# A change to a kernel

A Trainium2 kernel in raw Bass. Each change is traced through the code before it is run; then its result is given, and at the end why.

## The inputs

From the reference program:

~~~python
kernel_name = 'mk_flamingo_gated_d1_seqx_r4_1efb4c'
~~~

The reference program's inputs, by name, type and shape:

~~~text
x: float32 [8, 256, 512]
ctx_512: float32 [8, 256, 128]
g_xattn: float32 [1]
g_ffn: float32 [1]
L0_xattn_q_norm_w: float32 [512]
L0_xattn_k_norm_w: float32 [128]
L0_xattn_w_out: float32 [512, 512]
L0_ffn_A: float32 [64, 16, 512]
L0_ffn_B: float32 [64, 512, 16]
L0_ffn_W: float32 [512, 512]
L0_ffn_bias: float32 [512]
~~~

## The kernel

This version passes the check below. Parts that the changes do not touch are left out, as marked.

~~~python
import numpy as np
import concourse.bass as bass
from concourse import mybir
from contextlib import ExitStack
F32 = mybir.dt.float32
F32R = mybir.dt.float32r
BF16 = mybir.dt.bfloat16
ALU = mybir.AluOpType
ACT = mybir.ActivationFunctionType
AX = mybir.AxisListType
P = 128
BATCHES, SEQ, DIM = 8, 256, 512
TILES = SEQ // P
HEADS, KV = 16, 4
HD = DIM // HEADS
GROUP = HEADS // KV
CTX = KV * HD
CHUNKS = DIM // P
ADAPTERS, RANK, TOPK = 64, 16, 4
PER_CHUNK = P // RANK
ROUTES = ADAPTERS // PER_CHUNK
EPS = 1e-5
SCALE = HD ** -0.5
NEG = -1e30
LOWEST = -3.0e38
SHIFT_ROW = 3 * HD
CONST_COLS = {}
# ... lines 28 to 32 left out
N_CONST = _at
N_KEPT = CONST_COLS["mask"][1]
BANKS = 6
def _unit_order():
    u = [("F", "yT", 0), ("F", "yT", 1)]
    for v in range(4):
        u += [("A", "scores", 4 * v + k) for k in range(4)] + [("F", "vecs", v)]
    u += [("A", "maxT", 0), ("F", "ssq", 0), ("F", "normT", 0)]
    u += [("A", "st", n) for n in range(4)]
    u += [("F", "maskT", 0)] + [("A", "st", n) for n in range(4, 6)]
    u += [("F", "spread", v) for v in range(4)] + [("A", "st", n) for n in range(6, 12)]
    u += [("A", "pv", 0), ("A", "pv", 1), ("N", "qkT", 0), ("N", "qkT", 1), ("N", "qkT", 2), ("F", "vsum", 0)]
    u += [("A", "pv", 2), ("A", "pv", 3), ("A", "proj", 0), ("A", "proj", 1)]
    return u
UNITS = _unit_order()
PLACE = {(kind, n): at for at, (_, kind, n) in enumerate(UNITS)}
def bank_of(kind, n):
    return PLACE[(kind, n)] % BANKS
def held_before(kind, n, here, before):
    at = PLACE[(kind, n)]
    for k in range(at - 1, -1, -1):
        if k % BANKS == at % BANKS and UNITS[k][0] in here:
            return (*UNITS[k], 0)
    for k in range(len(UNITS) - 1, -1, -1):
        if k % BANKS == at % BANKS and UNITS[k][0] in before:
            return (*UNITS[k], 1)
    return None
def build(nc, a):
    ctx = ExitStack()
    with ctx:
        def sb(name, shape, dt=F32):
            return ctx.enter_context(nc.sbuf_tensor(name, [P, *shape], dt))
        def sem(name):
            return ctx.enter_context(nc.semaphore(name))
        arena = (nc.sbuf_base + 31) // 32 * 32
        probs0 = sb("probs0", [KV, GROUP * P])
        probs1 = sb("probs1", [KV, 2, GROUP * P])
# ... lines 70 to 81 left out
        x_res = sb("x_res", [TILES, DIM])
# ... lines 83 to 99 left out
        roped = sb("roped", [TILES, DIM])
# ... lines 101 to 129 left out
        v_hi = sb("v_hi", [SEQ], F32R)
        v_lo = sb("v_lo", [SEQ], F32R)
        qw_b = vecs[:, 4:6, :].rearrange("p a b -> p (a b)")
        kw_b = vecs[:, 6, 0:CTX]
        trig = ssqT[:, 0:2 * TILES * HD]
        stage = [x_out[:, :, :].rearrange("p a b -> p (a b)"),
                 spread[:, :, :].rearrange("p a b -> p (a b)").bitcast(F32),
                 *(nc.alloc_sbuf_tensor_at(f"in_yT_{k}", [P, PIECE], F32, offset=y_arena + 4 * PIECE * k)[:, :]
                   for k in range(2)),
                 *(probs1[:, g, :, :].rearrange("p k c -> p (k c)") for g in range(1, KV))]
        banks = [ctx.enter_context(nc.psum_tensor(f"bank{k}", [P, 512], F32)) for k in range(BANKS)]
        acc = [ctx.enter_context(nc.psum_tensor(f"acc{t}", [P, 512], F32)) for t in range(TILES)]
        def bank(kind, n):
            return banks[bank_of(kind, n)]
        PER = dict(
            x_loaded=16, ctx_loaded=16, values_loaded=16, res_loaded=16, stacked0=96, stacked1=96, stacked2=96, stacked3=96, shift_stacked=32,
            x_out_free=32,
            yT_done=2, scores_done=16, vecs_done=4, ssq_done=1, maxT_done=1, normT_done=1, st_done=12,
            maskT_done=1, spread_done=4, pv_done=4, vsum_done=1, qkT_done=3, proj_done=2, acc_done=2,
# ... lines 149 to 154 left out
        ONCE = ("const_loaded", "trig_loaded", "expand_loaded", "vectors_loaded", "gates_loaded", "w_hi_done",
                "w_lo_by_pool", "w_lo_by_dve", *(f"w{s}_loaded" for s in range(len(stage))), "tables", "gated", "constants", "expand_ready", "fills", "exponents")
        S = {k: sem(k) for k in (*PER, *ONCE)}
        def wait(eng, name, batch, done=None):
            eng.wait_ge(S[name], PER[name] * batch + (PER[name] if done is None else done))
        def settled_wait(eng, name, batch, done=None):
            value = PER[name] * batch + (PER[name] if done is None else done)
            if not isinstance(batch, int):
                value = eng.compute_val(value)
                eng.wait_ge(S[name], 1)
            eng.wait_ge(S[name], value)
        def split_lo(eng, c):
            s = c % len(stage)
            eng.wait_ge(S["w_hi_done"], c + 1)
            ins = eng.tensor_tensor(w_part(w_lo, c), stage[s], w_part(w_hi, c).bitcast(F32), ALU.subtract)
            if c == X_OUT_LAST:
                ins.then_inc(S["x_out_free"], 32)
            else:
                ins.then_inc(S["w_lo_by_pool" if c in LO_BY_POOL else "w_lo_by_dve"], 1)
        def wait_split(eng, c):
            if c == X_OUT_LAST:
                eng.wait_ge(S["x_out_free"], 32)
            elif c in LO_BY_POOL:
                eng.wait_ge(S["w_lo_by_pool"], LO_BY_POOL.index(c) + 1)
            else:
                eng.wait_ge(S["w_lo_by_dve"], LO_BY_DVE.index(c) + 1)
        def wait_all_split(eng):
            eng.wait_ge(S["x_out_free"], 32)
            eng.wait_ge(S["w_lo_by_pool"], len(LO_BY_POOL) - 1)
            eng.wait_ge(S["w_lo_by_dve"], len(LO_BY_DVE))
        READ = {"yT": lambda n: ("yT_lo_ready", n + 1), "scores": lambda n: ("maxed", 2 * n + 2),
                "vecs": lambda n: ("vecs_ready", n + 1), "ssq": lambda n: ("ssqT_ready", 1),
                "maxT": lambda n: ("minus_ready", 1), "normT": lambda n: ("norms_taken", 1),
                "st": lambda n: ("exp_done", n + 1), "maskT": lambda n: ("chosenT_ready", 1),
                "spread": lambda n: ("spread_ready", n + 1),
                "pv": lambda n: (("sums_taken", "quotient_ready")[n % 2], n // 2 + 1),
                "vsum": lambda n: ("v_lo_ready", 1), "qkT": lambda n: ("qk_lo_ready", n + 1),
                "proj": lambda n: ("x1_ready", n + 1)}
        AHEAD = {"A": 0, "F": -1, "N": 1}
        def tile_of(u):
            return (u, 0, 0) if u < KV else ((u - KV) // 2, 1 - (u - KV) % 2, 1)
        def chain(eng, name, batch):
            count = [0]
            def did(ins, last=False):
                count[0] += 1
                assert count[0] <= PER[name]
                ins.then_inc(S[name], 1)
            def settle():
                wait(eng, name, batch, count[0])
            return did, settle
        def halves(ap, s):
            return ap.rearrange("p (g n s d) -> p g n s d", g=KV, s=2, d=HD // 2)[:, :, :, s, :]
        def run(eng, step):
            step(-1, "NX", "")
            step(0, "ANX", "N")
            with eng.Fori(1, BATCHES - 2) as i:
                step(i, "FANX", "AN")
            step(BATCHES - 2, "FAN", "FAN")
            step(BATCHES - 1, "FA", "FAN")
            step(BATCHES, "F", "FA")
        block = ctx.enter_context(nc.Block())
        @block.sync
        def _(sp):
            def load_values(b):
                sp.dma_start(values[:, :, :], a["ctx"][b].rearrange("(t p) c -> p t c", p=P)
                             ).then_inc(S["values_loaded"], 16)
            def load_res(b):
                sp.dma_start(x_res[:, :, :], a["x"][b].rearrange("(t p) c -> p t c", p=P)
                             ).then_inc(S["res_loaded"], 16)
            def step(i, here, before):
                if here == "NX":
                    sp.dma_start(trig, a["const"][:, CONST_COLS["cos"][0]:CONST_COLS["sin"][1]]
                                 ).then_inc(S["trig_loaded"], 16)
                    sp.dma_start(qw_b, a["qw"].broadcast_to([P, DIM])).then_inc(S["vectors_loaded"], 16)
                    sp.dma_start(kw_b, a["kw"].broadcast_to([P, CTX])).then_inc(S["vectors_loaded"], 16)
                    sp.dma_start(const[:, :], a["const"][:, 0:N_KEPT]).then_inc(S["const_loaded"], 16)
                    sp.dma_start(gates[:, 0:1], a["g_x"].broadcast_to([P, 1])).then_inc(S["gates_loaded"], 16)
                    sp.dma_start(gates[:, 1:2], a["g_f"].broadcast_to([P, 1])).then_inc(S["gates_loaded"], 16)
                    sp.dma_start(gated_bias[:, :], a["bias"].broadcast_to([P, DIM])).then_inc(S["gates_loaded"], 16)
                    sp.dma_start(expand_f, a["const"][:, slice(*CONST_COLS["expand"])]
                                 ).then_inc(S["expand_loaded"], 16)
                if "A" in here:
                    if "A" in before:
                        wait(sp, "pv_done", i - 1)
                    load_values(i)
                    if "F" in here:
                        wait(sp, "biased", i - 1)
                        wait(sp, "y_ready", i - 1)
                    load_res(i)
                    wait(sp, "minus_ready", i)
                    for t in range(TILES):
                        sp.dma_start(q_stack[SHIFT_ROW:SHIFT_ROW + 1, :, t * P:(t + 1) * P].bitcast(F32),
                                     minus_max[t * HEADS:(t + 1) * HEADS, :]).then_inc(S["shift_stacked"], 16)
                if "N" in here:
                    wait(sp, "qk_lo_ready", i + 1)
                    for g in range(KV):
                        rows = slice(g * HD, (g + 1) * HD)
                        for part, (qs, ks) in enumerate(((q_hi, k_hi), (q_lo, k_hi), (q_hi, k_lo))):
                            to = slice(part * HD, (part + 1) * HD)
                            sp.dma_start(q_stack[to, g * GROUP:(g + 1) * GROUP, :].bitcast(F32), qs[rows]
                                         ).then_inc(S[f"stacked{g}"], 16)
                            sp.dma_start(k_stack[to, g, :].bitcast(F32), ks[rows]).then_inc(S[f"stacked{g}"], 16)
                if "F" in here:
                    for t in range(TILES):
                        wait(sp, "out_ready", i - 1, t + 1)
                        sp.dma_start(a["out"][i - 1][t * P:(t + 1) * P, :], x_out[:, t, :]
                                     ).then_inc(S["x_out_free"], 16)
            run(sp, step)
            wait(sp, "x_out_free", BATCHES)
        @block.tensor
        def _(pe):
            def step(i, here, before):
                def take(kind, n, implied=None):
                    held = held_before(kind, n, here, before)
                    if held:
                        stage_, k, m, ago = held
                        name, count = READ[k](m)
                        if name != implied:
                            wait(pe, name, i + AHEAD[stage_] - ago, count)
                    return bank(kind, n)
                def products(out, terms, name, first=True, last=True):
                    for k, (l, r) in enumerate(terms):
                        ins = nc.tensor.matmul(out, l, r, start=(first and k == 0),
                                               stop=(last and k == len(terms) - 1), skip_group_check=True)
                    if name:
                        ins.then_inc(S[name], 1)
                f, n = i - 1, i + 1
                def y_transposed(t):
                    wait(pe, "y_ready", f, t + 1)
                    ps = take("yT", t)
                    for c in range(CHUNKS):
                        ins = nc.tensor.transpose(ps[:, c * P:(c + 1) * P], scratch[:, t, c * P:(c + 1) * P], ident)
                    ins.then_inc(S["yT_done"], 1)
                def scores(u):
                    if u in (0, 2, 4, 6):
                        wait(pe, f"stacked{u // 2}", i)
                    ps = take("scores", u)
                    t = u // (HEADS // 2)
                    for k in range(2):
                        h = 2 * (u % (HEADS // 2)) + k
                        ins = nc.tensor.matmul(ps[:, k * SEQ:(k + 1) * SEQ],
                                               q_stack[0:SHIFT_ROW, h, t * P:(t + 1) * P],
                                               k_stack[0:SHIFT_ROW, h // GROUP, :], start=True, stop=True)
                    ins.then_inc(S["scores_done"], 1)
                def adapter_vecs(v):
                    if v == 0:
                        wait(pe, "yT_hi_ready", f)
                    ps = take("vecs", v)
                    for k in range(2):
# ... lines 304 to 308 left out
                        if v == 0 and k == 0:
                            wait(pe, "yT_lo_ready", f)
                        products(out, terms[2 * CHUNKS:], "vecs_done" if k else None, first=False)
                def squared_norms():
                    wait(pe, "squared", f)
                    ps = take("ssq", 0)
                    for parity in range(2):
                        for q in range(4):
                            ins = nc.tensor.matmul(ps[q * HD:(q + 1) * HD, 0:SEQ],
                                                   pick[:, parity * HD:(parity + 1) * HD],
                                                   squares[:, 2 * q + parity, :], start=(parity == 0),
                                                   stop=(parity == 1), skip_group_check=True)
                    ins.then_inc(S["ssq_done"], 1)
                def norms_transposed():
                    wait(pe, "ssqT_ready", f)
                    ps = take("normT", 0)
                    for t in range(TILES):
                        ins = nc.tensor.transpose(ps[:, t * P:(t + 1) * P], ssqT[:, t * P:(t + 1) * P], ident)
                    ins.then_inc(S["normT_done"], 1)
                def maxima_transposed():
                    wait(pe, "maxed", i)
                    ps = take("maxT", 0)
                    nc.tensor.transpose(ps[0:TILES * HEADS, 0:P], maxima[:, :], ident).then_inc(S["maxT_done"], 1)
                def base(t, start, end):
                    if start == end:
                        return
                    toks = slice(t * P, (t + 1) * P)
                    terms = [(y[:, c, toks], w[:, c, :]) for y, w in
                             ((yT_hi, w_hi["w"]), (yT_lo, w_hi["w"]), (yT_hi, w_lo["w"])) for c in range(CHUNKS)]
                    products(acc[t][:, :], terms[start:end], None, first=(start == 0), last=False)
                def scores_T(u):
                    if u == 0:
                        wait(pe, "shift_stacked", i)
                    ps = take("st", u)
                    g, kb, t = tile_of(u)
                    nc.tensor.matmul(ps[:, :], k_stack[0:SHIFT_ROW + 1, g, kb * P:(kb + 1) * P],
                                     q_stack[0:SHIFT_ROW + 1, g * GROUP:(g + 1) * GROUP, t * P:(t + 1) * P],
                                     start=True, stop=True).then_inc(S["st_done"], 1)
                def mask_transposed():
                    wait(pe, "routed", f)
                    ps = take("maskT", 0)[:, :].bitcast(BF16)
                    for t in range(TILES):
                        ins = nc.tensor.transpose(ps[:, t * P:(t + 1) * P], chosen[:, t, :], ident_bf[:, :])
                    ins.then_inc(S["maskT_done"], 1)
                def mask_spread(v):
                    if v == 0:
                        wait(pe, "chosenT_ready", f)
                    ps = take("spread", v)
                    for k in range(2):
                        ins = nc.tensor.matmul(ps[:, k * SEQ:(k + 1) * SEQ], expand[:, 2 * v + k, :], chosenT[:, :],
                                               start=True, stop=True)
                    ins.then_inc(S["spread_done"], 1)
                def attend(u):
                    t, with_values = u // 2, u % 2
                    if u == 0:
                        wait(pe, "values_loaded", i)
                    if not with_values:
                        wait(pe, "masked", i, 4 * (t + 1))
                        wait(pe, "exp_done", i, (4, 12)[t])
                    ps = take("pv", u)
                    for kb in range(t + 1):
                        for g in range(KV):
                            pr = probs1[:, g, kb, :] if t else probs0[:, g, :]
                            l = values[:, kb, g * HD:(g + 1) * HD] if with_values else ones[:, :]
                            ins = nc.tensor.matmul(ps[g * HD:(g + 1) * HD, :], l, pr, start=(kb == 0),
                                                   stop=(kb == t), skip_group_check=True)
                    ins.then_inc(S["pv_done"], 1)
                def chosen_sum():
                    wait(pe, "vsum_ready", f)
                    ps = take("vsum", 0)
                    nc.tensor.matmul(ps[:, 0:SEQ], spread_sum, ssqT[:, :], start=True, stop=True
                                     ).then_inc(S["vsum_done"], 1)
                def qk_transposed(u):
                    if u < TILES:
                        wait(pe, "q_roped", n, u + 1)
                    else:
                        wait(pe, "k_roped", n)
                    ps = take("qkT", u)
                    for c in range(CHUNKS if u < TILES else TILES):
                        src = roped[:, u, c * P:(c + 1) * P] if u < TILES else k_rope[:, c, :]
                        ins = nc.tensor.transpose(ps[:, c * P:(c + 1) * P], src, ident)
                    ins.then_inc(S["qkT_done"], 1)
                def project(t):
                    wait(pe, "o_hi_ready", i, t + 1)
                    ps = take("proj", t)
                    terms = [(o[:, t, c * P:(c + 1) * P], w[:, c, :]) for o, w in
                             ((o_hi, w_hi["o"]), (o_hi, w_lo["o"]), (o_lo, w_hi["o"])) for c in range(CHUNKS)]
                    products(ps[:, :], terms[:2 * CHUNKS], None, last=False)
                    wait(pe, "o_lo_ready", i, t + 1)
                    products(ps[:, :], terms[2 * CHUNKS:], "proj_done", first=False)
                def delta(t):
                    toks = slice(t * P, (t + 1) * P)
                    for k in range(2):
                        if t == 0:
                            wait(pe, "u_hi_ready", f, k + 1)
                        products(acc[t][:, :], [(u_hi[:, j, toks], w[:, j, :]) for w in (w_hi["b"], w_lo["b"])
                                                for j in range(4 * k, 4 * k + 4)], None, first=False, last=False)
                    if t == 0:
                        wait(pe, "u_lo_ready", f)
                    products(acc[t][:, :], [(u_lo[:, j, toks], w_hi["b"][:, j, :]) for j in range(ROUTES)],
                             "acc_done", first=False)
                if here == "NX":
                    pe.wait_ge(S["const_loaded"], 16)
                    pe.wait_ge(S["constants"], 1)
                    pe.wait_ge(S["fills"], 5)
                F, A, N = "F" in here, "A" in here, "N" in here
                if F:
# ... lines 416 to 420 left out
                            scores(4 * v + k)
                    if F:
                        adapter_vecs(v)
                if F:
                    base(0, 0, 4)
                if A:
                    maxima_transposed()
                if F:
                    squared_norms()
                    base(0, 4, 12)
                    norms_transposed()
                    base(1, 0, 3)
                if A:
                    for u in range(4):
                        scores_T(u)
                if F:
                    base(1, 3, 5)
                    mask_transposed()
                if A:
                    for u in range(4, 6):
                        scores_T(u)
                if F:
                    base(1, 5, 9 if A else 5)
                    for v in range(4):
                        mask_spread(v)
                    base(1, 9 if A else 5, 12)
                if A:
                    for u in range(6, 12):
                        scores_T(u)
                if N and not F:
                    for u in range(3):
                        qk_transposed(u)
                if A:
                    attend(0)
                    attend(1)
                if N and F:
                    for u in range(3):
                        qk_transposed(u)
                if F:
                    chosen_sum()
                if A:
                    attend(2)
                    attend(3)
                if here == "ANX":
                    wait_all_split(pe)
                    pe.wait_ge(S["expand_ready"], 1)
                if A:
                    project(0)
                    project(1)
                if F:
                    delta(0)
                    delta(1)
            run(pe, step)
        @block.scalar
        def _(act):
            def load_x(n):
                nc.scalar.dma_start(x_next[:, :, :], a["x"][n].rearrange("(t p) c -> p t c", p=P)
                                    ).then_inc(S["x_loaded"], 16)
                nc.scalar.dma_start(ctx_next[:, :, :], a["ctx"][n].rearrange("(t p) c -> p t c", p=P)
                                    ).then_inc(S["ctx_loaded"], 16)
            def load_weights(c):
                s = c % len(stage)
                if c >= len(stage):
                    wait_split(act, c - len(stage))
                nc.scalar.dma_start(stage[s], a["weights"][c]).then_inc(S[f"w{s}_loaded"], 16)
            def split_hi(c):
                act.wait_ge(S[f"w{c % len(stage)}_loaded"], 16 * (c // len(stage) + 1))
                nc.scalar.copy(w_part(w_hi, c), stage[c % len(stage)]).then_inc(S["w_hi_done"], 1)
            def step(i, here, before):
                f, n = i - 1, i + 1
                def exponentials(u):
                    g, kb, t = tile_of(u)
                    to = probs1[:, g, kb, :] if t else probs0[:, g, :]
                    wait(act, "st_done", i, u + 1)
                    nc.scalar.activation(to, bank("st", u)[:, :], ACT.Exp).then_inc(S["exp_done"], 1)
                def quotient_hi(t):
                    wait(act, "quotient_ready", i, t + 1)
                    nc.scalar.copy(o_hi[:, t, :], scratch[:, 1, :]).then_inc(S["o_hi_ready"], 1)
                if here == "NX":
                    load_x(0)
                    act.wait_ge(S["const_loaded"], 16)
                    for c in range(len(stage)):
                        load_weights(c)
                    for c in range(3):
                        split_hi(c)
                if here == "ANX":
                    act.wait_ge(S["expand_loaded"], 16)
                    nc.scalar.copy(expand[:, :, :].rearrange("p j c -> p (j c)"), expand_f
                                   ).then_inc(S["expand_ready"], 1)
                    act.wait_ge(S["gates_loaded"], 48)
                    nc.scalar.activation(gates[:, :], gates[:, :], ACT.Tanh).then_inc(S["gated"], 1)
                    for c in range(3, len(stage)):
                        split_hi(c)
                    wait(act, "stacked1", i)
                    for c in range(len(stage), len(W_PIECES)):
                        load_weights(c)
                    for c in range(len(stage), len(W_PIECES)):
                        split_hi(c)
                if "F" in here:
                    for t in range(TILES):
                        wait(act, "yT_done", f, t + 1)
                        nc.scalar.copy(yT_hi[:, :, t * P:(t + 1) * P],
                                       bank("yT", t)[:, :].rearrange("p (c q) -> p c q", c=CHUNKS)
                                       ).then_inc(S["yT_hi_ready"], 1)
                    for v in range(4):
                        ps = bank("vecs", v)[:, :].rearrange("p (k t) -> p k t", k=2)
                        wait(act, "vecs_done", f, v + 1)
                        nc.scalar.activation(squares[:, 2 * v:2 * v + 2, :], ps, ACT.Square).then_inc(S["squared"], 1)
                        if v == 0 and "A" in here:
                            for g in range(KV):
                                wait(act, f"stacked{g}", i)
                        nc.scalar.copy(vecs[:, 2 * v:2 * v + 2, :], ps).then_inc(S["vecs_ready"], 1)
                if "A" in here:
                    wait(act, "maxT_done", i)
                    nc.scalar.mul(minus_max[0:TILES * HEADS, :].bitcast(F32R), bank("maxT", 0)[0:TILES * HEADS, 0:P],
                                  -1.0).then_inc(S["minus_ready"], 1)
                if "F" in here:
                    wait(act, "ssq_done", f)
                    nc.scalar.copy(ssqT[:, :], bank("ssq", 0)[:, 0:SEQ]).then_inc(S["ssqT_ready"], 1)
                if "A" in here:
                    for u in range(4):
                        exponentials(u)
                if "F" in here:
                    wait(act, "maskT_done", f)
                    nc.scalar.copy(chosenT[:, :], bank("maskT", 0)[:, :].bitcast(BF16)[:, 0:SEQ]
                                   ).then_inc(S["chosenT_ready"], 1)
                if here == "ANX":
                    for c in range(len(W_PIECES)):
                        if c % len(stage) >= 4:
                            wait_split(act, c)
                if "A" in here:
                    for u in range(4, 6):
                        exponentials(u)
                if "F" in here:
                    for v in range(4):
                        wait(act, "spread_done", f, v + 1)
                        nc.scalar.copy(spread[:, 2 * v:2 * v + 2, :],
                                       bank("spread", v)[:, :].rearrange("p (k t) -> p k t", k=2)
                                       ).then_inc(S["spread_ready"], 1)
# ... lines 560 to 562 left out
                if "N" in here:
                    for t in range(TILES):
                        wait(act, "qkT_done", n, t + 1)
                        if t == 0 and "F" in here:
                            wait(act, "vsum_ready", f)
                        nc.scalar.copy(q_hi[:, :, t * P:(t + 1) * P].bitcast(F32R),
                                       bank("qkT", t)[:, :].rearrange("p (c q) -> p c q", c=CHUNKS)
                                       ).then_inc(S["qk_hi_ready"], 1)
                    wait(act, "qkT_done", n)
                    nc.scalar.copy(k_hi.bitcast(F32R), bank("qkT", 2)[:, 0:SEQ]).then_inc(S["qk_hi_ready"], 1)
                if "F" in here:
                    wait(act, "vsum_done", f)
                    nc.scalar.copy(v_hi[:, :], bank("vsum", 0)[:, 0:SEQ]).then_inc(S["v_hi_ready"], 1)
                if "A" in here:
                    quotient_hi(0)
                if "X" in here:
                    wait(act, "k_roped", n)
                    load_x(n + 1)
                if "A" in here:
# ... lines 582 to 584 left out
        def _(dve):
# ... lines 586 to 611 left out
                    did(dve.bn_aggr(k_aggr[:, t, :], k_stats[:, t, :]))
                settle()
                did(dve.tensor_scalar(rms[:, 0, :], aggr[:, :, 1], HD * (1.0 + EPS), HD * EPS * EPS,
                                      ALU.mult, ALU.add))
                did(dve.tensor_tensor(rms[:, 1, :], k_aggr[:, :, 0], k_aggr[:, :, 0], ALU.mult))
                settle()
                dve.scalar_tensor_tensor(out=rms[:, 1, :], in0=k_aggr[:, :, 1], scalar=EPS, in1=rms[:, 1, :],
                                         op0=ALU.add, op1=ALU.add).then_inc(S["rms_ready"], 1)
            normed, product = scratch[:, 0, :], scratch[:, 1, :]
            def rotate_queries(n, t, part):
                out = roped[:, t, :].rearrange("p (n g d) -> p g n d", n=GROUP, g=KV)
                heads = lambda ap: ap.rearrange("p (g n d) -> p g n d", g=KV, n=GROUP)
                if part == 0:
                    if t == 0:
                        wait(dve, "rooted", n)
                    dve.tensor_scalar(normed, x_next[:, t, :], aggr[:, t, 0:1], rms[:, 0, t:t + 1],
                                      ALU.subtract, ALU.mult).then_inc(S["q_step"], 1)
                    wait(dve, "q_step", n, 4 * t + 1)
                    for s in range(2):
                        dve.tensor_tensor(halves(product, s), halves(normed, 1 - s), halves(q_sin[:, t, :], s),
                                          ALU.mult).then_inc(S["q_step"], 1)
                else:
                    dve.tensor_tensor(out, heads(normed), heads(q_cos[:, t, :]), ALU.mult).then_inc(S["q_step"], 1)
                    wait(dve, "q_step", n, 4 * t + 4)
                    dve.tensor_tensor(out, out, heads(product), ALU.add).then_inc(S["q_roped"], 1)
            def rotate_keys(n):
                did, settle = chain(dve, "k_step", n)
                for t in range(TILES):
                    did(dve.tensor_scalar(k_norm[:, t, :], ctx_next[:, t, :], rms[:, 1, t:t + 1], None, ALU.mult))
                settle()
                flat = lambda ap: ap[:, :, :].rearrange("p t c -> p (t c)")
                swap = lambda ap, s: ap.rearrange("p (h s d) -> p h s d", s=2, d=HD // 2)[:, :, s, :]
                did(dve.tensor_tensor(flat(k_rope), flat(k_norm), flat(k_cos), ALU.mult))
                wait(dve, "q_roped", n)
                for s in range(2):
                    did(dve.tensor_tensor(swap(product[:, 0:TILES * CTX], s), swap(flat(k_norm), 1 - s),
                                          swap(flat(k_sin), s), ALU.mult))
                settle()
                dve.tensor_tensor(flat(k_rope), flat(k_rope), product[:, 0:TILES * CTX], ALU.add
                                  ).then_inc(S["k_roped"], 1)
            def maxima_of(b, units):
                for u in units:
                    t, ps = u // (HEADS // 2), bank("scores", u)
                    settled_wait(dve, "scores_done", b, u + 1)
                    if u >= 4:
                        settled_wait(dve, "maxed", b, 2 * u - 6)
                    for k in range(2):
                        h, keys = 2 * (u % (HEADS // 2)) + k, (t + 1) * P
                        slot = probs0[:, u % 4, k * SEQ:k * SEQ + keys]
                        dve.tensor_tensor_reduce(slot, ps[:, k * SEQ:k * SEQ + keys],
                                                 mask[:, 2 * P - keys:2 * P], 1.0, LOWEST, ALU.add, ALU.max,
                                                 maxima[:, t * HEADS + h:t * HEADS + h + 1]).then_inc(S["maxed"], 1)
            def route(f):
                did, settle = chain(dve, "route_step", f)
                wait(dve, "normT_done", f)
                dve.tensor_copy(norms[:, :, 0:ADAPTERS].rearrange("p t (q a) -> p t q a", q=4),
                                bank("normT", 0)[:, 0:TILES * P].rearrange("p (t q a) -> p t q a", t=TILES, q=4
                                                                          )[:, :, :, 0:RANK]
                                ).then_inc(S["norms_taken"], 1)
                settled_wait(dve, "norms_taken", f)
                for t in range(TILES):
                    did(dve.max(top[:, t, :], norms[:, t, 0:ADAPTERS]))
                settle()
                did(dve.tensor_copy(wanted[:, :, 0:TOPK], top[:, :, 0:TOPK]))
                settled_wait(dve, "route_step", f, 3)
                for t in range(TILES):
                    did(dve.match_replace(replaced[:, t, :], wanted[:, t, :], norms[:, t, :], -2.0))
                settle()
                dve.tensor_scalar(chosen[:, :, :].rearrange("p t (q a) -> p t q a", q=4)[:, :, :, 0:RANK],
                                  replaced[:, :, 0:ADAPTERS].rearrange("p t (q a) -> p t q a", q=4),
                                  -1.5, None, ALU.is_lt).then_inc(S["routed"], 1)
            def choose(f):
                for v in range(4):
                    wait(dve, "spread_ready", f, v + 1)
                    if v == 0:
                        wait(dve, "vecs_ready", f)
                    part = vecs[:, 2 * v:2 * v + 2, :]
                    dve.tensor_tensor(part, part, spread[:, 2 * v:2 * v + 2, :], ALU.mult).then_inc(S["picked"], 1)
                wait(dve, "picked", f)
                dve.tensor_reduce(ssqT[:, :], vecs[:, :, :].rearrange("p j t -> p t j"), AX.X, ALU.add
                                  ).then_inc(S["vsum_ready"], 1)
            sums = scratch[:, 0, :]
            def inverse_sums(b, t):
                wait(dve, "pv_done", b, 2 * t + 1)
                dve.transpose(sums, bank("pv", 2 * t)[:, :]).then_inc(S["sums_taken"], 1)
                wait(dve, "sums_taken", b, t + 1)
                dve.reciprocal(inverse[:, :], sums.rearrange("p (k r) -> p k r", r=HD)[:, :, 0]
                               ).then_inc(S["norm_step"], 1)
                wait(dve, "norm_step", b, 2 * t + 1)
                dve.transpose(sums, inverse[:, :].unsqueeze(2).broadcast_to([P, DIM // HD, HD])
                              ).then_inc(S["norm_step"], 1)
            def quotient(b, t):
                wait(dve, "norm_step", b, 2 * t + 2)
                wait(dve, "pv_done", b, 2 * t + 2)
                if t:
                    wait(dve, "o_hi_ready", b, t)
                dve.tensor_tensor(scratch[:, 1, :], bank("pv", 2 * t + 1)[:, :], sums, ALU.mult
                                  ).then_inc(S["quotient_ready"], 1)
            def quotient_lo(b, t):
                wait(dve, "o_hi_ready", b, t + 1)
                dve.tensor_tensor(o_lo[:, t, :], scratch[:, 1, :], o_hi[:, t, :].bitcast(F32), ALU.subtract
                                  ).then_inc(S["o_lo_ready"], 1)
            def v_low(f):
                wait(dve, "v_hi_ready", f)
                dve.tensor_tensor(v_lo[:, :], bank("vsum", 0)[:, 0:SEQ], v_hi[:, :].bitcast(F32), ALU.subtract
                                  ).then_inc(S["v_lo_ready"], 1)
            def spread_v(f, b):
                if b is not None:
                    wait(dve, "pv_done", b)
                for k in range(2):
                    js = slice(4 * k, 4 * k + 4)
                    dve.tensor_tensor(u_hi[:, js, :], spread[:, js, :],
                                      v_hi[:, :].bitcast(F32).unsqueeze(1).broadcast_to([P, 4, SEQ]), ALU.mult
                                      ).then_inc(S["u_hi_ready"], 1)
            def low_queries(n, t):
                cols = slice(t * P, (t + 1) * P)
                wait(dve, "qk_hi_ready", n, t + 1)
                dve.tensor_tensor(q_lo[:, :, cols].bitcast(F32R),
                                  bank("qkT", t)[:, :].rearrange("p (c q) -> p c q", c=CHUNKS),
                                  q_hi[:, :, cols], ALU.subtract).then_inc(S["qk_lo_ready"], 1)
            def low_keys(n):
                wait(dve, "qk_hi_ready", n)
                dve.tensor_tensor(k_lo.bitcast(F32R), bank("qkT", 2)[:, 0:SEQ], k_hi, ALU.subtract
                                  ).then_inc(S["qk_lo_ready"], 1)
# ... lines 736 to 741 left out
                    dve.scalar_tensor_tensor(out=x_res[:, t, :], in0=bank("proj", t)[:, :], scalar=gates[:, 0:1],
                                             in1=x_res[:, t, :], op0=ALU.mult, op1=ALU.add
                                             ).then_inc(S["x1_ready"], 1)
# ... lines 745 to 754 left out
            def result(f):
                wait(dve, "biased", f)
                for t in range(TILES):
                    wait(dve, "acc_done", f, t + 1)
                    dve.scalar_tensor_tensor(out=x_out[:, t, :], in0=acc[t][:, :], scalar=gates[:, 1:2],
                                             in1=x_out[:, t, :], op0=ALU.mult, op1=ALU.add
                                             ).then_inc(S["out_ready"], 1)
            def step(i, here, before):
# ... lines 763 to 776 left out
                if "F" in here:
                    for t in range(TILES):
                        wait(dve, "yT_hi_ready", f, t + 1)
                        cols = slice(t * P, (t + 1) * P)
                        dve.tensor_tensor(yT_lo[:, :, cols],
                                          bank("yT", t)[:, :].rearrange("p (c q) -> p c q", c=CHUNKS),
                                          yT_hi[:, :, cols].bitcast(F32), ALU.subtract
                                          ).then_inc(S["yT_lo_ready"], 1)
                if here == "ANX":
                    split_lo(dve, 5)
                    split_lo(dve, 6)
                if "A" in here:
                    maxima_of(i, range(0, 4))
                    if "N" in here and "F" in here:
                        rotate_queries(n, 0, 0)
                    maxima_of(i, range(4, 8))
                    if "N" in here and "F" in here:
                        rotate_queries(n, 0, 1)
                    maxima_of(i, range(8, HEADS))
                if here == "ANX":
                    split_lo(dve, 11)
                if "N" in here:
                    if "F" not in here:
                        rotate_queries(n, 0, 0)
                        rotate_queries(n, 0, 1)
                    rotate_queries(n, 1, 0)
                    rotate_queries(n, 1, 1)
                    rotate_keys(n)
                if here == "ANX":
                    for c in (8, 9, 10):
                        split_lo(dve, c)
                if "F" in here:
                    route(f)
                    choose(f)
                if "N" in here and "F" not in here:
                    low_queries(n, 0)
                    low_queries(n, 1)
                    low_keys(n)
                if "A" in here:
                    inverse_sums(i, 0)
                    quotient(i, 0)
                if "N" in here and "F" in here:
                    low_queries(n, 0)
                if "A" in here:
                    quotient_lo(i, 0)
                    inverse_sums(i, 1)
                if "N" in here and "F" in here:
                    low_queries(n, 1)
                    low_keys(n)
                if "A" in here:
                    quotient(i, 1)
                if "F" in here:
                    v_low(f)
                if "A" in here:
                    quotient_lo(i, 1)
                if "F" in here:
                    spread_v(f, i if "A" in here else None)
                if here == "NX":
                    dve.wait_ge(S["gated"], 1)
                    dve.tensor_scalar(gated_bias[:, :], gated_bias[:, :], gates[:, 1:2], None, ALU.mult
                                      ).then_inc(S["gated"], 1)
# ... lines 838 to 845 left out
        def _(pool):
            def step(i, here, before):
                f, n = i - 1, i + 1
                def root(batch):
                    wait(pool, "rms_ready", batch)
                    flat = rms[:, :, :].rearrange("p a t -> p (a t)")
                    pool.tensor_tensor(flat, flat, minus_half[:, :], ALU.pow).then_inc(S["rooted"], 1)
# ... lines 853 to 867 left out
                if "A" in here:
                    for u in range(8):
                        t, g = u // KV, u % KV
                        block_ = (probs1[:, g, 1, :] if t else probs0[:, g, :]).rearrange("p (n q) -> p n q", n=GROUP)
                        settled_wait(pool, "exp_done", i, 5 + 2 * g if t else g + 1)
                        pool.affine_select(out=block_, in_=block_, compare_op=ALU.is_ge, fill=0.0, base=0,
                                           pattern=[[0, GROUP], [1, P]], channel_multiplier=-1
# ... lines 875 to 884 left out
                if "A" in here:
                    for t in range(TILES):
                        wait(pool, "var_ready", i, t + 1)
                        pool.tensor_tensor(r_rms[:, t:t + 1], r_rms[:, t:t + 1], minus_half[:, 0:1], ALU.pow
                                           ).then_inc(S["y_rooted"], 1)
                if "X" in here and here != "NX":
                    root(n + 1)
            run(pool, step)
W_PIECES = [("o", 0), ("o", 1), ("a", 0), ("a", 1), ("a", 2), ("a", 3), ("w", 0), ("w", 1),
            ("b", 0), ("b", 1), ("b", 2), ("b", 3)]
PIECE = 1024
LO_BY_POOL, LO_BY_DVE, X_OUT_LAST = (0, 1, 2, 3, 4, 7), (5, 6, 11, 8, 9, 10), 7
def w_part(w, c):
    name, k = W_PIECES[c]
    return w[name][:, :, :].rearrange("p a b -> p (a b)")[:, k * PIECE:(k + 1) * PIECE]
def constants():
    t = np.zeros((P, N_CONST), np.float32)
    def put(name, value):
        t[:, slice(*CONST_COLS[name])] = np.asarray(value, np.float32).reshape(P, -1)
    r = np.arange(P)
    put("ident", np.eye(P))
# ... lines 906 to 921 left out
def kernel(**inputs):
    import concourse.bacc as bacc
    from concourse.bass_utils import run_bass_kernel_spmd
    w_out, A, B, W = (np.asarray(inputs[k]) for k in ("L0_xattn_w_out", "L0_ffn_A", "L0_ffn_B", "L0_ffn_W"))
# ... lines 926 to 939 left out
    for name, value in given.items():
        value = np.ascontiguousarray(value)
        arrays[f"in_{name}"] = value
        a[name] = nc.dram_tensor(f"in_{name}", value.shape, mybir.dt.from_np(value.dtype), kind="ExternalInput").ap()
    a["out"] = nc.dram_tensor("out_0", (BATCHES, SEQ, DIM), F32, kind="ExternalOutput").ap()
# ... lines 945 to 948 left out
~~~

## The check

Each version is built for the chip and then run in the instruction-level simulator with its race detector on. The run must end, and the outputs must be finite and agree with the reference within bounds. A version can fail by a data race, a semaphore race, a deadlock, NaN or inf, wrong values, a read of memory that it has not written, or a refusal by the build. The simulator fills memory that was never written with NaN and refuses most reads of bytes that still belong to an earlier tile. The race detector takes semaphore waits and drains, with what follows from them, as order. Queue order serves between TensorE's matmuls and transposes, except in the row-tile case below; on another engine it does not order a compute instruction's write after an earlier compute instruction's read, whatever the distance. It also counts as data races, when nothing orders them, two engines on one PSUM bank and 32-partition quadrant, reads included; two matmuls from different row tiles of one tiling mode into one bank and quadrant; and two Pool instructions in which different Q7 cores both read or both write the same 16 partitions, the cores being counted from each operand's start partition. A wait on an engine's compute instruction covers its earlier compute instructions. Most reads of SBUF or PSUM bytes last written under another tensor's name are refused, padding included.

## Change 1, to the kernel above

~~~diff
--- before.py
+++ after.py
@@ -41,8 +41,8 @@
     u += [("A", "st", n) for n in range(4)]
     u += [("F", "maskT", 0)] + [("A", "st", n) for n in range(4, 6)]
     u += [("F", "spread", v) for v in range(4)] + [("A", "st", n) for n in range(6, 12)]
-    u += [("A", "pv", 0), ("A", "pv", 1), ("N", "qkT", 0), ("N", "qkT", 1), ("N", "qkT", 2), ("F", "vsum", 0)]
-    u += [("A", "pv", 2), ("A", "pv", 3), ("A", "proj", 0), ("A", "proj", 1)]
+    u += [("A", "pv", 0), ("A", "pv", 1), ("N", "qkT", 0), ("N", "qkT", 1), ("N", "qkT", 2)]
+    u += [("A", "pv", 2), ("A", "pv", 3), ("F", "vsum", 0), ("A", "proj", 0), ("A", "proj", 1)]
     return u
 UNITS = _unit_order()
 PLACE = {(kind, n): at for at, (_, kind, n) in enumerate(UNITS)}
@@ -136,7 +136,8 @@
                  spread[:, :, :].rearrange("p a b -> p (a b)").bitcast(F32),
                  *(nc.alloc_sbuf_tensor_at(f"in_yT_{k}", [P, PIECE], F32, offset=y_arena + 4 * PIECE * k)[:, :]
                    for k in range(2)),
-                 *(probs1[:, g, :, :].rearrange("p k c -> p (k c)") for g in range(1, KV))]
+                 *(probs1[:, g, :, :].rearrange("p k c -> p (k c)") for g in range(1, KV)),
+                 x_res[:, :, :].rearrange("p a b -> p (a b)")]
         banks = [ctx.enter_context(nc.psum_tensor(f"bank{k}", [P, 512], F32)) for k in range(BANKS)]
         acc = [ctx.enter_context(nc.psum_tensor(f"acc{t}", [P, 512], F32)) for t in range(TILES)]
         def bank(kind, n):
@@ -191,6 +192,9 @@
                 "vsum": lambda n: ("v_lo_ready", 1), "qkT": lambda n: ("qk_lo_ready", n + 1),
                 "proj": lambda n: ("x1_ready", n + 1)}
         AHEAD = {"A": 0, "F": -1, "N": 1}
+        def heads_of(u):
+            g, t, pair = u // 4, u // 2 % 2, u % 2
+            return (GROUP * g + 2 * pair, GROUP * g + 2 * pair + 1), t
         def tile_of(u):
             return (u, 0, 0) if u < KV else ((u - KV) // 2, 1 - (u - KV) % 2, 1)
         def chain(eng, name, batch):
@@ -240,6 +244,8 @@
                     if "F" in here:
                         wait(sp, "biased", i - 1)
                         wait(sp, "y_ready", i - 1)
+                    if here == "ANX":
+                        wait_split(sp, 7)
                     load_res(i)
                     wait(sp, "minus_ready", i)
                     for t in range(TILES):
@@ -286,12 +292,11 @@
                         ins = nc.tensor.transpose(ps[:, c * P:(c + 1) * P], scratch[:, t, c * P:(c + 1) * P], ident)
                     ins.then_inc(S["yT_done"], 1)
                 def scores(u):
-                    if u in (0, 2, 4, 6):
-                        wait(pe, f"stacked{u // 2}", i)
+                    heads, t = heads_of(u)
+                    if u % GROUP == 0:
+                        wait(pe, f"stacked{heads[0] // GROUP}", i)
                     ps = take("scores", u)
-                    t = u // (HEADS // 2)
-                    for k in range(2):
-                        h = 2 * (u % (HEADS // 2)) + k
+                    for k, h in enumerate(heads):
                         ins = nc.tensor.matmul(ps[:, k * SEQ:(k + 1) * SEQ],
                                                q_stack[0:SHIFT_ROW, h, t * P:(t + 1) * P],
                                                k_stack[0:SHIFT_ROW, h // GROUP, :], start=True, stop=True)
@@ -427,20 +432,21 @@
                     maxima_transposed()
                 if F:
                     squared_norms()
-                    base(0, 4, 12)
+                    base(0, 4, 12 if A else 6)
                     norms_transposed()
+                    base(0, 12 if A else 6, 12)
                     base(1, 0, 3)
                 if A:
                     for u in range(4):
                         scores_T(u)
                 if F:
-                    base(1, 3, 5)
+                    base(1, 3, 5 if A else 3)
                     mask_transposed()
                 if A:
                     for u in range(4, 6):
                         scores_T(u)
                 if F:
-                    base(1, 5, 9 if A else 5)
+                    base(1, 5 if A else 3, 9 if A else 5)
                     for v in range(4):
                         mask_spread(v)
                     base(1, 9 if A else 5, 12)
@@ -456,11 +462,11 @@
                 if N and F:
                     for u in range(3):
                         qk_transposed(u)
-                if F:
-                    chosen_sum()
                 if A:
                     attend(2)
                     attend(3)
+                if F:
+                    chosen_sum()
                 if here == "ANX":
                     wait_all_split(pe)
                     pe.wait_ge(S["expand_ready"], 1)
@@ -511,7 +517,7 @@
                     nc.scalar.activation(gates[:, :], gates[:, :], ACT.Tanh).then_inc(S["gated"], 1)
                     for c in range(3, len(stage)):
                         split_hi(c)
-                    wait(act, "stacked1", i)
+                    wait(act, "stacked3", i)
                     for c in range(len(stage), len(W_PIECES)):
                         load_weights(c)
                     for c in range(len(stage), len(W_PIECES)):
@@ -545,9 +551,8 @@
                     nc.scalar.copy(chosenT[:, :], bank("maskT", 0)[:, :].bitcast(BF16)[:, 0:SEQ]
                                    ).then_inc(S["chosenT_ready"], 1)
                 if here == "ANX":
-                    for c in range(len(W_PIECES)):
-                        if c % len(stage) >= 4:
-                            wait_split(act, c)
+                    for c in (4, 5, 6):
+                        wait_split(act, c)
                 if "A" in here:
                     for u in range(4, 6):
                         exponentials(u)
@@ -618,7 +623,7 @@
                 dve.scalar_tensor_tensor(out=rms[:, 1, :], in0=k_aggr[:, :, 1], scalar=EPS, in1=rms[:, 1, :],
                                          op0=ALU.add, op1=ALU.add).then_inc(S["rms_ready"], 1)
             normed, product = scratch[:, 0, :], scratch[:, 1, :]
-            def rotate_queries(n, t, part):
+            def rotate_queries(n, t, part, after):
                 out = roped[:, t, :].rearrange("p (n g d) -> p g n d", n=GROUP, g=KV)
                 heads = lambda ap: ap.rearrange("p (g n d) -> p g n d", g=KV, n=GROUP)
                 if part == 0:
@@ -631,6 +636,9 @@
                         dve.tensor_tensor(halves(product, s), halves(normed, 1 - s), halves(q_sin[:, t, :], s),
                                           ALU.mult).then_inc(S["q_step"], 1)
                 else:
+                    if t == 0 and after:
+                        for g in range(KV):
+                            wait(dve, f"stacked{g}", n - 1)
                     dve.tensor_tensor(out, heads(normed), heads(q_cos[:, t, :]), ALU.mult).then_inc(S["q_step"], 1)
                     wait(dve, "q_step", n, 4 * t + 4)
                     dve.tensor_tensor(out, out, heads(product), ALU.add).then_inc(S["q_roped"], 1)
@@ -651,12 +659,12 @@
                                   ).then_inc(S["k_roped"], 1)
             def maxima_of(b, units):
                 for u in units:
-                    t, ps = u // (HEADS // 2), bank("scores", u)
+                    (heads, t), ps = heads_of(u), bank("scores", u)
                     settled_wait(dve, "scores_done", b, u + 1)
                     if u >= 4:
                         settled_wait(dve, "maxed", b, 2 * u - 6)
-                    for k in range(2):
-                        h, keys = 2 * (u % (HEADS // 2)) + k, (t + 1) * P
+                    for k, h in enumerate(heads):
+                        keys = (t + 1) * P
                         slot = probs0[:, u % 4, k * SEQ:k * SEQ + keys]
                         dve.tensor_tensor_reduce(slot, ps[:, k * SEQ:k * SEQ + keys],
                                                  mask[:, 2 * P - keys:2 * P], 1.0, LOWEST, ALU.add, ALU.max,
@@ -788,22 +796,20 @@
                 if "A" in here:
                     maxima_of(i, range(0, 4))
                     if "N" in here and "F" in here:
-                        rotate_queries(n, 0, 0)
+                        rotate_queries(n, 0, 0, "A" in here)
                     maxima_of(i, range(4, 8))
                     if "N" in here and "F" in here:
-                        rotate_queries(n, 0, 1)
+                        rotate_queries(n, 0, 1, "A" in here)
                     maxima_of(i, range(8, HEADS))
-                if here == "ANX":
-                    split_lo(dve, 11)
                 if "N" in here:
                     if "F" not in here:
-                        rotate_queries(n, 0, 0)
-                        rotate_queries(n, 0, 1)
-                    rotate_queries(n, 1, 0)
-                    rotate_queries(n, 1, 1)
+                        rotate_queries(n, 0, 0, "A" in here)
+                        rotate_queries(n, 0, 1, "A" in here)
+                    rotate_queries(n, 1, 0, "A" in here)
+                    rotate_queries(n, 1, 1, "A" in here)
                     rotate_keys(n)
                 if here == "ANX":
-                    for c in (8, 9, 10):
+                    for c in (7, 9, 10, 11):
                         split_lo(dve, c)
                 if "F" in here:
                     route(f)
@@ -822,9 +828,10 @@
                     inverse_sums(i, 1)
                 if "N" in here and "F" in here:
                     low_queries(n, 1)
+                if "A" in here:
+                    quotient(i, 1)
+                if "N" in here and "F" in here:
                     low_keys(n)
-                if "A" in here:
-                    quotient(i, 1)
                 if "F" in here:
                     v_low(f)
                 if "A" in here:
@@ -893,7 +900,7 @@
 W_PIECES = [("o", 0), ("o", 1), ("a", 0), ("a", 1), ("a", 2), ("a", 3), ("w", 0), ("w", 1),
             ("b", 0), ("b", 1), ("b", 2), ("b", 3)]
 PIECE = 1024
-LO_BY_POOL, LO_BY_DVE, X_OUT_LAST = (0, 1, 2, 3, 4, 7), (5, 6, 11, 8, 9, 10), 7
+LO_BY_POOL, LO_BY_DVE, X_OUT_LAST = (0, 1, 2, 3, 4, 8), (5, 6, 7, 9, 10, 11), 8
 def w_part(w, c):
     name, k = W_PIECES[c]
     return w[name][:, :, :].rearrange("p a b -> p (a b)")[:, k * PIECE:(k + 1) * PIECE]
~~~

### Trace

1. The diff in order.
- Unit list: `vsum` moves from before `pv 2` to after `pv 3`, so the banks of pv2, pv3 and vsum change.
- `stage` gains x_res as an eighth staging buffer, and semaphore w7_loaded with it.
- `heads_of` renumbers scores by key group.
- SP in ANX waits for split 7 before load_res(0).
- PE `scores` waits for the stacked semaphores at u = 0, 4, 8, 12.
- `base` ranges change for the F-only step.
- chosen_sum moves after attend(3).
- ACT waits for stacked3 instead of stacked1, and for splits (4, 5, 6).
- `rotate_queries` gains waits on the four stacked semaphores.
- `maxima_of` uses heads_of.
- DVE splits become 5, 6 and then 7, 9, 10, 11.
- low_keys moves after quotient(i, 1).
- LO_BY_POOL, LO_BY_DVE and X_OUT_LAST are renumbered.

2. Banks. Places: yT 0-1, scores and vecs 2-21, maxT 22, ssq 23, normT 24, st0-3 25-28, maskT 29, st4-5 30-31, spread 32-35, st6-11 36-41, pv0 42, pv1 43, qkT 44-46. Then pv2 47 (bank 5), pv3 48 (bank 0), vsum 49 (bank 1), proj 50-51 (banks 2, 3).
 - pv2 follows st11 at 41: it waits exp_done 12.
 - pv3 follows pv0 at 42: sums_taken 1, incremented by the transpose that reads pv0.
 - vsum follows pv1 at 43: quotient_ready 1, incremented by the reader of pv1. In the last step (F alone) the holder is yT1 at place 1: yT_lo_ready 2.
 - PE issues attend(2), attend(3), chosen_sum, project, which is the unit order.

3. Wrap to the next step. yT0 (bank 0) finds pv3: quotient_ready 2 of batch i-1. yT1 (bank 1) finds vsum: v_lo_ready of batch i-2, which is the previous step's f. In step 1, before = "AN", so it finds pv1 instead: quotient_ready 1, with vsum never used yet. Scores 3 (place 5, bank 5) finds pv2: sums_taken 2. Scores 2 (bank 4) finds qkT2: qk_lo_ready 3, which is low_keys wherever it stands. Every reader is named.

4. Does the later chosen_sum close a cycle? ACT copies v_hi after `wait(act, "vsum_done", f)` and only then runs quotient_hi(0). DVE's `quotient_lo(i, 0)` needs that o_hi_ready. PE before chosen_sum needs exp_done 12, masked 8, sums_taken 1, quotient_ready 1, vsum_ready and the qk inputs. On DVE all of its share stands before quotient_lo(i, 0): rotate_queries, rotate_keys, choose, inverse_sums(i, 0), quotient(i, 0). low_queries(n, 0), before quotient_lo(i, 0) too, needs ACT's first qkT copy, which precedes the v_hi copy. The cycle does not form, in steps 1 to 6 or in the FA step.

5. low_keys after quotient(i, 1): quotient(i, 1) needs pv_done 4 and o_hi_ready 1, neither dependent on low_keys. Its write of scratch[:, 1] comes after quotient_lo(i, 0) read it on the same queue; norm_step 4 is incremented by a DVE instruction issued after that read, and the wait on it covers the earlier ones.

6. Scores. u=0: g 0, t 0, heads 0, 1. u=3: g 0, t 1, heads 2, 3. u=6: g 1, t 1, heads 4, 5. u=15: g 3, t 1, heads 14, 15. All 16 × 2 pairs (t, h) occur once. `u % GROUP == 0` gives stacked0 at 0 and stacked3 at 12; six DMAs make 96, which is PER. maxima_of uses the same map and writes `t * HEADS + h`. The slot reuse wait is 2u-6, which is unit u-4's second increment. Values agree.

7. Later stacked waits: who relied on scores 6 implying stacked3? rotate_queries(n, 0, 1) ran after maxima 4-7, so roped may share bytes with a stack source. The four added waits at `n - 1` = i close that before the write. Part 0 ran formerly with only stacked0 and stacked1 implied, so its scratch target cannot have depended on groups 2 and 3. ACT's squares for v = 0 likewise; its vecs copy still waits for all four. Can an increment for batch n meet the new DVE wait? SP issues those after full qk_lo_ready of n, made by DVE after this wait. Ordered.

8. Staging. There are now 2+2+3+1 = 8 stages; x_res holds 2 × 512 = 1024 elements, equal to PIECE. Loads 0-7 go out in NX. Piece 8 reuses stage 0 after split 0, 9 stage 1, 10 and 11 stages 2 and 3; all wait on Pool counts 1-4. split_hi(8) waits w0_loaded 32; split_hi(7) waits w7_loaded 16. The last x_out piece is 8, which is X_OUT_LAST and belongs to Pool. DVE's order 5, 6, 7, 9, 10, 11 equals its tuple. Pool's issuing lines are left out.

9. Does x_res still hold weights when load_res(0) lands? `wait_split(sp, 7)` is w_lo_by_dve ≥ 3, split_lo(7). That instruction waited w_hi_done ≥ 8, so ACT's read and the load are before it too. Another use of x_res in NX might sit in left-out lines; the printed staging views (trig in ssqT, qw_b in vecs) are elsewhere.

10. Does SP's wait deadlock? It precedes SP's minus_ready and shift_stacked. DVE reaches split 7 after maxima 0-15 and the rotations, which need PE scores but no shift row. split_hi(7) on ACT comes before `wait(act, "stacked3", i)`, which SP served in step -1. Of the splits, ACT then waits only for Pool's before minus_max. scores_T waits longer, yet nothing before split 7 needs it.

11. Reuse of the other stages. probs1 groups 1-3 hold pieces 4, 5, 6 only, now that 11 sits in stage 3; ACT waits those three before exponentials(4). spread (piece 9) and the yT arena (10, 11) are rewritten in step 1 after PE work that follows `wait_all_split(pe)`: x_out_free 32, Pool 5, DVE 6. The lengths are unchanged.

12. base. With A: tile 0 runs 0-4, 4-12, 12-12 (returns); tile 1 runs 0-3, 3-5, 5-9, 9-12. Without A: tile 0 runs 0-4, 4-6, 6-12; tile 1 runs 0-3, 3-3 (returns), 3-5, 5-12. Each covers 12 terms once with one start at 0.

13. Weighing. No printed line yields a fault. The riskiest new access is load_res(0) over the staged piece 7, closed by `wait_split(sp, 7)`; next is roped, closed by the stacked waits. What remains is the hidden Pool split order and hidden aliases. The forecast is a pass.

Verdict before the run: it passes the check (chance of passing: 83 in 100).

### Result

The version passed the check.

## Why change 1 passed

A near version failed with a data race:

~~~text
RaceCondition: Single-core race (core 0)
WRITE(roped) without proper synchronization with prior op READ(roped) that updates stacked2 to 160, but this WRITE only waited on stacked2 >= 96. The prior op is SDMA packets on HWDGE queue of SP (qSPDynamicHW) engines 0,1,2,3,4,5,6,7,8,9,10,11,12,13,14,15 (#51 on engine 0).
Prior Instruction I-113 :  SP DMACopy out=[dt.float32@k_stack_set+33280:[[1024, 32], [1, 256]]] in=[dt.float32@roped_set+65536:[[1024, 32], [1, 256]]] queue=qSPDynamicHW mode=Copy oob_is_err=True cce_op=AluOpType.bypass single_packet=False ant_dge_precooked=False  update:S[stacked2]+=16
[cut]
~~~

From that version to this one:

~~~diff
--- before.py
+++ after.py
@@ -624,5 +624,5 @@
                                          op0=ALU.add, op1=ALU.add).then_inc(S["rms_ready"], 1)
             normed, product = scratch[:, 0, :], scratch[:, 1, :]
-            def rotate_queries(n, t, part):
+            def rotate_queries(n, t, part, after):
                 out = roped[:, t, :].rearrange("p (n g d) -> p g n d", n=GROUP, g=KV)
                 heads = lambda ap: ap.rearrange("p (g n d) -> p g n d", g=KV, n=GROUP)
@@ -637,4 +637,7 @@
                                           ALU.mult).then_inc(S["q_step"], 1)
                 else:
+                    if t == 0 and after:
+                        for g in range(KV):
+                            wait(dve, f"stacked{g}", n - 1)
                     dve.tensor_tensor(out, heads(normed), heads(q_cos[:, t, :]), ALU.mult).then_inc(S["q_step"], 1)
                     wait(dve, "q_step", n, 4 * t + 4)
@@ -794,15 +797,15 @@
                     maxima_of(i, range(0, 4))
                     if "N" in here and "F" in here:
-                        rotate_queries(n, 0, 0)
+                        rotate_queries(n, 0, 0, "A" in here)
                     maxima_of(i, range(4, 8))
                     if "N" in here and "F" in here:
-                        rotate_queries(n, 0, 1)
+                        rotate_queries(n, 0, 1, "A" in here)
                     maxima_of(i, range(8, HEADS))
                 if "N" in here:
                     if "F" not in here:
-                        rotate_queries(n, 0, 0)
-                        rotate_queries(n, 0, 1)
-                    rotate_queries(n, 1, 0)
-                    rotate_queries(n, 1, 1)
+                        rotate_queries(n, 0, 0, "A" in here)
+                        rotate_queries(n, 0, 1, "A" in here)
+                    rotate_queries(n, 1, 0, "A" in here)
+                    rotate_queries(n, 1, 1, "A" in here)
                     rotate_keys(n)
                 if here == "ANX":
~~~

The most fragile place was the first write of `roped` in `rotate_queries`, part 1 with t = 0. In the loop it runs after `maxima_of(i, range(4, 8))`. Before the change, units 0 to 7 waited on all four stacked semaphores (u = 0, 2, 4, 6), so DVE's wait on scores_done implied that every stacking DMA had finished. With `heads_of`, PE waits at u = 0, 4, 8, 12, so units 0 to 7 cover only groups 0 and 1.

The near version lacks the added waits and races. Its message names an SP DMA that reads bytes of the `roped` set at partition 64, rows 64 to 95: group 2's `k_hi`, copied for part 1 into k_stack. It is the fourth of six DMAs, so stacked2 goes to 96 + 64 = 160, while the write was ordered only after 96, batch 0's total. The writing instruction is cut; likely it is that first part-1 write.

This version adds `wait(dve, f"stacked{g}", n - 1)` for every g; for batch 1 that means 192. The guard `t == 0 and after` suffices, since t = 1 follows on DVE. The deciding rule is the check's, that semaphore waits give order, shown by the message; the Trainium skill agrees that a DMA's data is settled only at its full count.

On a chip. No chip run of this version is shown, and a pass in the simulator leaves that open.

The trace in hindsight. The forecast was right. Step 7 decided it: it saw the lost implication, suspected shared bytes and named the four waits; the message confirms the alias, whose declaration is left out.

Step 3 is false for steps 2 to 5: it says "yT1 (bank 1) finds vsum" and excepts only step 1. The whole `Fori` body is built with "AN", so every loop trip waits quotient_ready 1 there, not only step 1. The vsum readers are still ordered, because the preceding `delta(0)` waits on u_hi_ready, which DVE issues after v_low.

Step 7 also leaves group 1 open: part 0 of the rotation and the v = 0 squares now have only stacked0 implied, formerly stacked1 too. The pass settles this for the simulator, as it does the Pool order (step 8) and x_res aliases (step 9), which rested on left-out lines.

To carry over. When work units are renumbered so that a producer's waits come later, list each write elsewhere that relied on an early unit implying those waits, and check that it now waits for the full DMA count of the batch whose bytes it overwrites.
